# A change to a kernel

A Trainium2 kernel in raw Bass. Each change is traced through the code before it is run; then its result is given, and at the end why.

## The inputs

From the reference program:

~~~python
kernel_name = 'mk_gnn_preln_d2_gnn_r8_8da96c'
~~~

The reference program's inputs, by name, type and shape:

~~~text
x: float32 [1250, 512]
src: int32 [21250]
dst: int32 [21250]
edge_attr_20: float32 [21250, 20]
edge_attr_3: float32 [21250, 3]
edge_weight: float32 [21250]
L0_gnn_W_in2f_s: float32 [128, 128]
L0_gnn_W_in2f_v: float32 [128, 128]
L0_gnn_Wf1: float32 [20, 128]
L0_gnn_bf1: float32 [128]
L0_gnn_Wf2: float32 [128, 768]
L0_gnn_bf2: float32 [768]
L0_gnn_W1_s: float32 [256, 128]
L0_gnn_W1_v: float32 [256, 128]
L0_gnn_W2_s: float32 [128, 128]
L0_gnn_W2_v: float32 [128, 128]
L1_gnn_W1: float32 [128, 512]
L1_gnn_b1: float32 [128]
L1_gnn_W2: float32 [64, 128]
L1_gnn_b2: float32 [64]
L1_gnn_Wd1: float32 [128, 64]
L1_gnn_bd1: float32 [128]
L1_gnn_Wd2: float32 [256, 128]
L1_gnn_bd2: float32 [256]
L1_gnn_Wd3: float32 [512, 256]
L1_gnn_bd3: float32 [512]
~~~

## The kernel

This version passes the check below. Parts that the changes do not touch are left out, as marked.

~~~python
from contextlib import ExitStack
import numpy as np
import concourse.bass as bass
import concourse.mybir as mybir
F32 = mybir.dt.float32
BF16 = mybir.dt.bfloat16
F16 = mybir.dt.float16
I32 = mybir.dt.int32
U32 = mybir.dt.uint32
ALU = mybir.AluOpType
ACT = mybir.ActivationFunctionType
AX_X = mybir.AxisListType.X
P = 128
N = 1250
NB = (N + P - 1) // P
NPAD = NB * P
LAST = N - (NB - 1) * P
E = 21250
EP, EC = 125, 170
SW = 64
SB = NPAD // SW
HALF = NPAD // 2
GT = 3
GROUPS = 62
NT = GROUPS * GT
assert NT >= (E + SB * (P - 1)) // P and GROUPS % 2 == 0
NTX = NT + 2 * GT
D = 512
C = 128
RBF = 20
RW = 32
CO, SRCL, KEYS, KEYD, DST = 20, 24, 25, 26, 27
NOBODY = 2000.0
Y0 = float(1.0 / np.sqrt(4.0 * np.pi))
Y1 = float(np.sqrt(3.0 / (4.0 * np.pi)))
EPS = 1e-5
SORT_UNROLL = 10
def gnn_kernel(nc, a, out):
    ctx = ExitStack()
    with ctx:
        def sem(name):
            return ctx.enter_context(nc.semaphore(name))
        def keep(name, shape, dt):
            return ctx.enter_context(nc.sbuf_tensor(name, shape, dt))
        rec_dram = nc.dram_tensor("rec_dram", [E + 1, RW], F32).ap()
        node_dram = nc.dram_tensor("node_dram", [NPAD, D], F32).ap()
        AGG = keep("AGG", [P, SB, D], F32)
        AT = keep("AT", [P, SB, HALF], F32)
        X = keep("X", [P, NB, D], F32)
        EIDX = keep("EIDX", [P, NTX], U32)
        FLUSH = keep("FLUSH", [1, NT + 1], I32)
        BLOCK = keep("BLOCK", [1, NT + 1], I32)
        ident = keep("ident", [P, P], F32)
        onesf = keep("onesf", [P, P], F32)
        w2p = keep("w2p", [P, 4, C], F32)
        bias3 = keep("bias3", [3, D], BF16)
        ones3 = keep("ones3", [3, P], BF16)
        wf1 = keep("wf1", [GT * RW, GT, C], F32)
        bf1c = keep("bf1c", [P, 1], F32)
        w1s = keep("w1s", [P, 2, C], F32)
        w1v = keep("w1v", [P, 2, C], F32)
        w2s = keep("w2s", [P, C], F32)
        w2v = keep("w2v", [P, C], F32)
        w1T = keep("w1T", [P, 4, P], F32)
        w2T = keep("w2T", [P, SW], F32)
        wd1T = keep("wd1T", [P, P], F32)
        wd2T = keep("wd2T", [P, 2 * P], F32)
        wd3T = keep("wd3T", [P, 2, D], F32)
        b1c = keep("b1c", [P, 1], F32)
        b2c = keep("b2c", [P, 1], F32)
        bd1c = keep("bd1c", [P, 1], F32)
        bd2c = keep("bd2c", [P, 2], F32)
        bd3r = keep("bd3r", [P, D], F32)
        epsc = keep("epsc", [P, 1], F32)
        halfc = keep("halfc", [P, 1], F32)
        iota64 = keep("iota64", [P, SW], F32)
        iotah = keep("iotah", [P, HALF], F16)
        prologue(nc, a, locals())
        edge_loop(nc, locals())
        epilogue(nc, out, locals())
def spread(ap, axis, n):
    shape = list(ap.shape)
    shape[axis] = n
    return ap.broadcast_to(shape)
class Chain:
    def __init__(self, engine, semaphore):
        self.engine, self.semaphore, self.count = engine, semaphore, 0
    def link(self, instruction):
        self.count += 1
        instruction.then_inc(self.semaphore, 1)
        self.engine.wait_ge(self.semaphore, self.count)
def prologue(nc, a, k):
    AGG, AT, X, EIDX, FLUSH = k["AGG"], k["AT"], k["X"], k["EIDX"], k["FLUSH"]
# ... lines 94 to 96 left out
    with ExitStack() as ctx:
        def sb(name, shape, dt):
            return ctx.enter_context(nc.sbuf_tensor("sort_" + name, shape, dt))
        def ps(name, shape, dt=F32):
            return ctx.enter_context(nc.psum_tensor("sort_" + name, shape, dt))
        def sem(name):
            return ctx.enter_context(nc.semaphore("sort_" + name))
        REC = sb("REC", [EP, EC, RW], F32)
        rec0 = sb("rec0", [1, RW], F32)
        srci = sb("srci", [EP, EC], I32)
        dsti = sb("dsti", [EP, EC], I32)
        tmpi = sb("tmpi", [EP, EC], I32)
        dirs = sb("dirs", [EP, EC, 3], F32)
        rcut = sb("rcut", [EP, EC], F32)
# ... lines 111 to 114 left out
        lane = sb("lane", [EP, EC], F32)
        tile = sb("tile", [EP, EC], F32)
        MASK = AT[0:EP, :, 0:EC]
        scanflat = AGG[:, :, :].rearrange("p b d -> p (b d)")[0:EP, 0:SB * EC]
        SCAN = scanflat.rearrange("p (b c) -> p b c", b=SB)
        zeros = sb("zeros", [EP, 2 * NTX], BF16)
        le = AGG[0:1, :, :].rearrange("p b d -> p (b d)")[:, 0:(NT + 1) * (SB - 1)].rearrange("p (t b) -> p t b", b=SB - 1)
        cum = sb("cum", [EP, SB], F32)
        cumx = sb("cumx", [EP, SB], F32)
        cnt = sb("cnt", [EP, SB], F32)
        adj = sb("adj", [EP, SB], F32)
        nti = sb("nti", [P, SB], I32)
        ntf = sb("ntf", [P, SB], F32)
        incl = sb("incl", [P, SB], F32)
        excl = sb("excl", [P, SB], F32)
        tcol = sb("tcol", [1, NT + 1], F32)
        blkt = sb("blkt", [1, NT + 2], F32)
        neq = sb("neq", [1, NT + 1], F32)
        upper = sb("upper", [P, P], F32)
        iotab = sb("iotab", [P, SB], F32)
        iotal = sb("iotal", [P, P], BF16)
        iotat = sb("iotat", [P, NTX], BF16)
        colno = sb("colno", [P, EC], F32)
        partno = sb("partno", [P, 1], F32)
        RING = SORT_UNROLL
        lhot = sb("lhot", [EP, RING, P], BF16)
        thot = sb("thot", [EP, RING, 2, NTX], BF16)
        eidf = sb("eidf", [P, NTX], F32)
        win = sb("win", [P, 2, C], F32)
        w1raw = sb("w1raw", [P, D], F32)
        w2raw = sb("w2raw", [SW, P], F32)
        wd1raw = sb("wd1raw", [P, 2, SW], F32)
        wd2raw = sb("wd2raw", [P, 2, P], F32)
        wd3raw = sb("wd3raw", [P, 4, 2 * P], F32)
        wf2raw = sb("wf2raw", [P, D], F32)
        bf2r = sb("bf2r", [3, D], F32)
        bhi = sb("bhi", [3, D], BF16)
# ... lines 152 to 158 left out
        shift = sb("shift", [P, NB], F32)
        spare = AGG[:, :, :].rearrange("p b d -> p (b d)")[:, SB * EC + EC:]
        H = spare[:, 0:2 * D].rearrange("p (i d) -> p i d", i=2)
        sq = spare[0:EP, 2 * D:2 * D + 3 * EC].rearrange("p (c i) -> p c i", i=3)
        HT = sb("HT", [P, 2, 4, P], F32)
        GS = sb("GS", [P, 2, D], F32)
# ... lines 165 to 207 left out
        def _(sp):
            sp.dma_start(srci[:, :], a["src"].rearrange("(p c) -> p c", p=EP)).then_inc(s_edges, 16)
            sp.dma_start(dsti[:, :], a["dst"].rearrange("(p c) -> p c", p=EP)).then_inc(s_edges, 16)
            sp.dma_start(dirs[:, :, :], a["edge_attr_3"].rearrange("(p c) i -> p c i", p=EP)).then_inc(s_dirs, 16)
            sp.dma_start(rcut[:, :], a["edge_weight"].rearrange("(p c) -> p c", p=EP)).then_inc(s_dirs, 16)
            sp.wait_ge(s_xzero, 1)
            sp.dma_start(X[:, 0:NB - 1, :],
                         a["x"][0:(NB - 1) * P, :].rearrange("(b p) d -> p b d", p=P)).then_inc(s_x, 16)
            sp.dma_start(X[0:LAST, NB - 1, :], a["x"][(NB - 1) * P:N, :]).then_inc(s_x, 16)
            for i, name in enumerate(("W_in2f_s", "W_in2f_v")):
                sp.dma_start(win[:, i, :], a["L0_gnn_" + name]).then_inc(s_raw, 16)
            sp.dma_start(w1raw[:, :], a["L1_gnn_W1"]).then_inc(s_raw, 16)
            sp.dma_start(w2raw[:, :], a["L1_gnn_W2"]).then_inc(s_raw, 16)
            for i in range(2):
                sp.dma_start(wd1raw[:, i, :], a["L1_gnn_Wd1"]).then_inc(s_raw, 16)
            sp.dma_start(wd2raw[:, :, :], a["L1_gnn_Wd2"].rearrange("(j p) n -> p j n", p=P)).then_inc(s_raw, 16)
            sp.dma_start(wd3raw[:, :, :], a["L1_gnn_Wd3"].rearrange("(j p) n -> p j n", p=P)).then_inc(s_raw, 16)
            sp.dma_start(wf2raw[:, :], a["L0_gnn_Wf2"][:, 0:D]).then_inc(s_raw, 16)
            for i in range(3):
                sp.dma_start(bf2r[i:i + 1, :], a["L0_gnn_bf2"][0:D].rearrange("(o n) -> o n", o=1)).then_inc(s_raw, 16)
            sp.wait_ge(s_rec, 1)
            sp.dma_start(rec_dram[1:E + 1, :].rearrange("(p c) w -> p c w", p=EP), REC[:, :, :]).then_inc(s_recs, 16)
            sp.dma_start(rec_dram[0:1, :], rec0[:, :]).then_inc(s_recs, 16)
            for b in range(NB):
                sp.wait_ge(s_gc, b + 1)
                sp.dma_start(node_dram[b * P:(b + 1) * P, :], GS[:, b % 2, :]).then_inc(s_gout[b % 2], 16)
            for i in range(2):
                sp.wait_ge(s_gout[i], 16 * (NB // 2))
            sp.wait_ge(s_recs, 32)
        @block.scalar
        def _(act):
            act.dma_start(REC[:, :, 0:RBF], a["edge_attr_20"].rearrange("(p c) w -> p c w", p=EP)).then_inc(s_attr, 16)
            n = 0
            act.wait_ge(s_xzero, 2)
            for i in range(GT):
                act.dma_start(wf1[RW * i:RW * i + RBF, i, :], a["L0_gnn_Wf1"]).then_inc(s_weights, 16)
            act.dma_start(k["bf1c"][:, :], a["L0_gnn_bf1"].rearrange("(p o) -> p o", o=1)).then_inc(s_weights, 16)
            for w, name in ((k["w1s"], "W1_s"), (k["w1v"], "W1_v")):
                act.dma_start(w[:, :, :], a["L0_gnn_" + name].rearrange("(f k) c -> f k c", k=2)).then_inc(s_weights, 16)
            for w, name in ((k["w2s"], "W2_s"), (k["w2v"], "W2_v")):
                act.dma_start(w[:, :], a["L0_gnn_" + name]).then_inc(s_weights, 16)
            act.dma_start(k["b1c"][:, :], a["L1_gnn_b1"].rearrange("(p o) -> p o", o=1)).then_inc(s_weights, 16)
            for i in range(2):
                act.dma_start(k["b2c"][SW * i:SW * i + SW, :],
                              a["L1_gnn_b2"].rearrange("(p o) -> p o", o=1)).then_inc(s_weights, 16)
            act.dma_start(k["bd1c"][:, :], a["L1_gnn_bd1"].rearrange("(p o) -> p o", o=1)).then_inc(s_weights, 16)
            for i in range(2):
                act.dma_start(k["bd2c"][:, i:i + 1],
                              a["L1_gnn_bd2"][P * i:P * i + P].rearrange("(p o) -> p o", o=1)).then_inc(s_weights, 16)
            act.dma_start(k["bd3r"][:, :], spread(a["L1_gnn_bd3"].rearrange("(o n) -> o n", o=1), 0, P)).then_inc(s_weights, 16)
            act.wait_ge(s_norm2, 1)
            act.activation(norm[:, :], gain[:, :], ACT.Sqrt).then_inc(s_norm, 1)
            act.wait_ge(s_var, 1)
            act.wait_ge(s_const, 1)
            act.activation(std[:, :], mv[:, :, 1], ACT.Sqrt, bias=k["epsc"][:, 0:1]).then_inc(s_std, 1)
            act.wait_ge(s_ln, 1)
            def normalise(b):
                if b >= 2:
                    act.wait_ge(s_ht, b - 1)
                act.activation(H[:, b % 2, :], X[:, b, :], ACT.Relu, bias=shift[:, b:b + 1],
                               scale=rstd[:, b:b + 1]).then_inc(s_h, 1)
            normalise(0)
            for b in range(NB):
                if b + 1 < NB:
                    normalise(b + 1)
                act.wait_ge(s_ht, b + 1)
                act.copy(HT[:, b % 2, :, :].rearrange("p c n -> p (c n)"), psT[:, b % 2, :]).then_inc(s_htc, 1)
                act.wait_ge(s_g, b + 1)
                if b >= 2:
                    act.wait_ge(s_gout[b % 2], 16 * (b // 2))
                act.mul(GS[:, b % 2, :], psG[:, b % 2, :], float(C) ** -0.5).then_inc(s_gc, 1)
            for n, dst in enumerate((k["w1T"][:, :, :].rearrange("p c n -> p (c n)"), None,
                                     k["wd3T"][:, 0, :], k["wd3T"][:, 1, :])):
                act.wait_ge(s_wt, n + 1)
                if dst is not None:
                    act.copy(dst, psW[:, :]).then_inc(s_wtc, 1)
                else:
                    act.copy(k["w2T"][:, :], psW[:, 0:SW])
                    act.copy(k["wd1T"][:, :], psW[:, P:2 * P])
                    act.copy(k["wd2T"][:, :], psW[:, 2 * P:4 * P]).then_inc(s_wtc, 1)
            act.wait_ge(s_weights, 16 * 15)
        @block.gpsimd
        def _(pool):
            chain = Chain(pool, p_chain)
            pool.memset(X[:, NB - 1, :], 0.0).then_inc(s_xzero, 1)
            pool.memset(wf1[:, :, :], 0.0).then_inc(s_xzero, 1)
            pool.memset(k["epsc"][:, :], EPS)
            pool.memset(k["halfc"][:, :], 0.5)
            pool.memset(zeros[:, :], 0.0)
            pool.memset(ones3[:, :], 1.0)
            pool.memset(REC[:, :, DST + 1:RW], 0.0)
            chain.link(pool.memset(rec0[:, :], 0.0))
            chain.link(pool.memset(rec0[:, SRCL:KEYD + 1], NOBODY))
            pool.iota(iotab[:, :], [[1, SB]], base=0, channel_multiplier=0, allow_small_or_imprecise_dtypes=True)
            pool.iota(iotal[:, :], [[1, P]], base=0, channel_multiplier=0, allow_small_or_imprecise_dtypes=True)
            pool.iota(iotat[:, :], [[1, NTX]], base=0, channel_multiplier=0, allow_small_or_imprecise_dtypes=True)
            pool.iota(colno[:, :], [[1, EC]], base=1, channel_multiplier=0, allow_small_or_imprecise_dtypes=True)
            pool.iota(partno[:, :], [[0, 1]], base=0, channel_multiplier=1, allow_small_or_imprecise_dtypes=True)
            pool.iota(tcol[:, :], [[1, NT + 1]], base=0, channel_multiplier=0, allow_small_or_imprecise_dtypes=True)
            pool.iota(k["iota64"][:, :], [[1, SW]], base=0, channel_multiplier=0, allow_small_or_imprecise_dtypes=True)
            pool.iota(k["iotah"][:, :], [[1, HALF]], base=0, channel_multiplier=0, allow_small_or_imprecise_dtypes=True)
            chain.link(pool.memset(onesf[:, :], 1.0))
            chain.link(pool.affine_select(out=ident[:, :], in_=onesf[:, :], compare_op=ALU.is_equal, fill=0.0, base=0,
                                          pattern=[[-1, P]], channel_multiplier=1))
            pool.affine_select(out=upper[:, :], in_=onesf[:, :], compare_op=ALU.is_ge, fill=0.0, base=-1,
                               pattern=[[1, P]], channel_multiplier=-1).then_inc(s_const, 1)
            pool.wait_ge(s_const, 1)
            pool.sem_inc(s_iden, 1)
            pool.wait_ge(s_pos, 1)
            pool.memset(AT[:, :, :], 0.0).then_inc(p_zero, 1)
            pool.wait_ge(s_le, 1)
            pool.wait_ge(s_ht, NB)
            pool.memset(AGG[:, :, :], 0.0).then_inc(p_zero, 1)
            pool.wait_ge(p_zero, 2)
        @block.vector
        def _(dve):
# ... lines 324 to 328 left out
            link(dve.tensor_scalar(tmpi[:, :], srci[:, :], SW - 1, None, ALU.bitwise_and))
            dve.tensor_scalar(hi[:, :], dsti[:, :], float(HALF), None, ALU.is_ge).then_inc(v_chain, 1)
            chain.count += 1
            dve.tensor_copy(REC[:, :, SRCL], tmpi[:, :]).then_inc(v_chain, 1)
# ... lines 333 to 354 left out
            dve.wait_ge(s_dirs, 32)
            link(dve.tensor_tensor(sq, dirs[:, :, :], dirs[:, :, :], ALU.mult))
            dve.tensor_reduce(gain[:, :], sq, AX_X, ALU.add).then_inc(s_norm2, 1)
            dve.wait_ge(s_tot, 1)
            link(dve.tensor_scalar(nti[:, :], psC[:, SB:2 * SB], float(P - 1), None, ALU.add))
            link(dve.tensor_scalar(nti[:, :], nti[:, :], 7, None, ALU.logical_shift_right))
            link(dve.tensor_copy(ntf[:, :], nti[:, :]))
            link(dve.tensor_tensor_scan(incl[:, :], ntf[:, :], onesf[:, 0:SB], 0.0, ALU.add, ALU.mult))
            link(dve.tensor_tensor(excl[:, :], incl[:, :], ntf[:, :], ALU.subtract))
            link(dve.tensor_tensor(adj[:, :], psC[0:EP, 0:SB], cumx[:, :], ALU.subtract))
            link(dve.scalar_tensor_tensor(out=adj[:, :], in0=excl[0:EP, :], scalar=float(P), in1=adj[:, :],
                                          op0=ALU.mult, op1=ALU.add))
            link(dve.tensor_tensor(SCAN, SCAN,
                                   spread(adj[:, :].rearrange("p (b o) -> p b o", o=1), 2, EC), ALU.add))
            link(dve.tensor_tensor(SCAN, SCAN, MASK, ALU.mult))
            link(dve.tensor_reduce(lane[:, :], SCAN.rearrange("p b c -> p c b"), AX_X, ALU.add))
            link(dve.tensor_scalar(tmpi[:, :], lane[:, :], -1.0, None, ALU.add))
            link(dve.tensor_scalar(dsti[:, :], tmpi[:, :], 7, None, ALU.logical_shift_right))
            link(dve.tensor_copy(tile[:, :], dsti[:, :]))
            link(dve.tensor_scalar(tmpi[:, :], tmpi[:, :], P - 1, None, ALU.bitwise_and))
            dve.tensor_copy(lane[:, :], tmpi[:, :]).then_inc(s_pos, 1)
            dve.wait_ge(s_pos, 1)
            dve.wait_ge(s_norm, 1)
            link(dve.reciprocal(norm[:, :], norm[:, :]))
            link(dve.scalar_tensor_tensor(out=gain[:, :], in0=norm[:, :], scalar=Y1, in1=rcut[:, :],
                                          op0=ALU.mult, op1=ALU.mult))
            dve.wait_ge(s_attr, 16)
            for i in range(3):
                link(dve.tensor_tensor(REC[:, :, CO + 1 + i], dirs[:, :, i], gain[:, :], ALU.mult))
            dve.tensor_scalar(REC[:, :, CO], rcut[:, :], Y0, None, ALU.mult).then_inc(s_rec, 1)
            dve.wait_ge(s_std, 1)
            link(dve.reciprocal(rstd[:, :], std[:, :]))
            dve.scalar_tensor_tensor(out=shift[:, :], in0=mv[:, :, 0], scalar=-1.0, in1=rstd[:, :],
                                     op0=ALU.mult, op1=ALU.mult).then_inc(s_ln, 1)
            link(dve.tensor_tensor(le, spread(tcol[:, :].rearrange("p (t o) -> p t o", o=1), 2, SB - 1),
                                   spread(incl[0:1, 0:SB - 1].rearrange("p (o b) -> p o b", o=1), 1, NT + 1), ALU.is_ge))
            link(dve.tensor_reduce(blkt[:, 1:NT + 2], le, AX_X, ALU.add))
            dve.sem_inc(s_le, 1)
            link(dve.tensor_scalar(blkt[:, 0:1], blkt[:, 1:2], 0.0, None, ALU.add))
            link(dve.memset(blkt[:, NT + 1:NT + 2], float(SB)))
            link(dve.tensor_tensor(neq[:, :], blkt[:, 0:NT + 1], blkt[:, 1:NT + 2], ALU.not_equal))
            dve.tensor_copy(FLUSH[:, :], neq[:, :])
            dve.tensor_copy(k["BLOCK"][:, :], blkt[:, 0:NT + 1])
            dve.wait_ge(s_raw, 16 * 12)
            dve.tensor_copy(w2p[:, :, :].rearrange("p (k h) f -> p h f k", k=2),
                            wf2raw[:, :].rearrange("p (h f k) -> p h f k", h=2, k=2))
            link(dve.tensor_copy(bsum[:, :].rearrange("p (k h f) -> p h f k", k=2, h=2),
                                 bf2r[:, :].rearrange("p (h f k) -> p h f k", h=2, k=2)))
            link(dve.tensor_copy(bhi[:, :], bsum[:, :]))
            link(dve.tensor_tensor(bres[:, :], bsum[:, :], bhi[:, :], ALU.subtract))
            link(dve.tensor_copy(bmid[:, :], bres[:, :]))
            link(dve.tensor_tensor(bres[:, :], bres[:, :], bmid[:, :], ALU.subtract))
            link(dve.tensor_scalar(bsum[:, :], bhi[:, :], ident[0:3, 0:1], None, ALU.mult))
            link(dve.scalar_tensor_tensor(out=bsum[:, :], in0=bmid[:, :], scalar=ident[0:3, 1:2], in1=bsum[:, :],
                                          op0=ALU.mult, op1=ALU.add))
            link(dve.scalar_tensor_tensor(out=bias3[:, :], in0=bres[:, :], scalar=ident[0:3, 2:3], in1=bsum[:, :],
                                          op0=ALU.mult, op1=ALU.add))
            dve.wait_ge(s_weights, 16 * 15)
            dve.tensor_scalar(k["w1s"][:, 0, :], k["w1s"][:, 0, :], float(2 * C) ** -0.5, None, ALU.mult)
            dve.tensor_scalar(k["w1s"][:, 1, :], k["w1s"][:, 1, :], float(6 * C) ** -0.5, None, ALU.mult)
            dve.tensor_scalar(k["w1v"][:, :, :], k["w1v"][:, :, :], float(2 * C) ** -0.5, None, ALU.mult)
            dve.tensor_scalar(k["w2s"][:, :], k["w2s"][:, :], float(C) ** -0.5, None, ALU.mult)
            link(dve.tensor_scalar(k["w2v"][:, :], k["w2v"][:, :], float(C) ** -0.5, None, ALU.mult))
            with dve.Fori(0, EC // SORT_UNROLL) as i:
                for u in range(SORT_UNROLL):
                    c = SORT_UNROLL * i + u
                    r = u
                    if u % (RING // 2) == 0:
                        dve.wait_ge(s_hotfree, 2 * i + u // (RING // 2) + 1)
                    dve.tensor_scalar(lhot[:, r, :], iotal[0:EP, :], lane[:, bass.ds(c, 1)], None, ALU.is_equal)
                    dve.tensor_scalar(thot[:, r, 0, :], iotat[0:EP, :], tile[:, bass.ds(c, 1)], partno[0:EP, :],
                                      ALU.is_equal, ALU.mult)
                    dve.tensor_scalar(thot[:, r, 1, :], iotat[0:EP, :], tile[:, bass.ds(c, 1)],
                                      colno[0:EP, bass.ds(c, 1)], ALU.is_equal, ALU.mult).then_inc(s_hot, 1)
            dve.wait_ge(s_perm, 1)
            link(dve.tensor_scalar(eidf[:, :], psE[:, 0:NTX], float(EC), None, ALU.mult))
            link(dve.tensor_tensor(EIDX[:, :], psE[:, NTX:2 * NTX], eidf[:, :], ALU.add))
        @block.tensor
        def _(pe):
# ... lines 434 to 466 left out
            for n, job in enumerate(jobs):
# ... lines 468 to 471 left out
                last.then_inc(s_wt, 1)
            pe.matmul(psE[:, 0:2 * NTX], zeros[0:1, 0:P], zeros[0:1, 0:2 * NTX], start=True, stop=False,
                      skip_group_check=True).then_inc(s_hotfree, 2)
            with pe.Fori(0, EC // SORT_UNROLL) as i:
                for u in range(SORT_UNROLL):
                    r = u
                    pe.wait_ge(s_hot, SORT_UNROLL * i + u + 1)
                    mm = pe.matmul(psE[:, 0:2 * NTX], lhot[:, r, :], thot[:, r, :, :].rearrange("p k t -> p (k t)"),
                                   start=False, stop=False, skip_group_check=True)
                    if (r + 1) % (RING // 2) == 0:
                        mm.then_inc(s_hotfree, 1)
            pe.matmul(psE[:, 0:2 * NTX], zeros[0:1, 0:P], zeros[0:1, 0:2 * NTX], start=False, stop=True,
                      skip_group_check=True).then_inc(s_perm, 1)
def edge_loop(nc, k):
    AGG, AT, EIDX, FLUSH, BLOCK = k["AGG"], k["AT"], k["EIDX"], k["FLUSH"], k["BLOCK"]
    ident, w2p, bias3, ones3, wf1, bf1c = k["ident"], k["w2p"], k["bias3"], k["ones3"], k["wf1"], k["bf1c"]
    halfc, iota64, iotah = k["halfc"], k["iota64"], k["iotah"]
    rec_dram, node_dram = k["rec_dram"], k["node_dram"]
    UN = 2 * GT
    with ExitStack() as ctx:
        def sb(name, shape, dt):
            return ctx.enter_context(nc.sbuf_tensor("loop_" + name, shape, dt))
        def ps(name, shape, dt=F32):
            return ctx.enter_context(nc.psum_tensor("loop_" + name, shape, dt))
        def sem(name):
            return ctx.enter_context(nc.semaphore("loop_" + name))
        stage = sb("stage", [P, 2, GT], U32)
        rec = sb("rec", [P, 2, GT, RW], F32)
        node = sb("node", [P, 2, GT, D], F32)
        fT = sb("fT", [GT * RW, P], F32)
        absz = sb("absz", [P, GT * P], F32)
        expz = sb("expz", [P, GT * P], F32)
        logz = sb("logz", [P, GT * P], F32)
        relz = sb("relz", [P, GT * P], F32)
        h = sb("h", [P, 2, GT * P], F32)
        hot = sb("hot", [P, 2, GT, SW], F32)
        shot = sb("shot", [P, 2, GT, 4, SW], F32)
        khot = sb("khot", [P, 2, GT, P], BF16)
        dhot = sb("dhot", [P, 2, GT, HALF], BF16)
        prod = sb("prod", [P, 2, 8, C], F32)
        zrow = sb("zrow", [1, D], BF16)
        psW = ps("psW", [P, 2, D])
        psZ = ps("psZ", [P, D])
        psF = ps("psF", [P, D])
        psA = ps("psA", [P, D])
        psN = ps("psN", [P, 2, D])
        staged = sem("staged")
        rec_in = [sem(f"rec_in{q}") for q in range(2)]
        node_in = [sem(f"node_in{q}") for q in range(2)]
        rec_turned = sem("rec_turned")
# ... lines 522 to 532 left out
        prod_done = sem("prod_done")
        summed = sem("summed")
        copied = sem("copied")
        flushed = sem("flushed")
        zeroed = sem("zeroed")
        pool_turn = sem("pool_turn")
        block = ctx.enter_context(nc.Block())
        @block.gpsimd
        def _(pool):
            def gather_rec(q):
                for j in range(GT):
                    pool.indirect_dma_start(out=rec[:, q, j, :], out_offset=None, in_=rec_dram,
                                            in_offset=bass.IndirectOffsetOnAxis(ap=stage[:, q, j:j + 1], axis=0)
                                            ).then_inc(rec_in[q], 16)
            def gather_node(q):
                for j in range(GT):
                    pool.indirect_dma_start(out=node[:, q, j, :], out_offset=None, in_=node_dram,
                                            in_offset=bass.IndirectOffsetOnAxis(
                                                ap=rec[:, q, j, DST:DST + 1].bitcast(U32), axis=0)
                                            ).then_inc(node_in[q], 16)
            pool.wait_ge(staged, 1)
            gather_rec(0)
            pool.wait_ge(staged, 2)
            gather_rec(1)
            pool.wait_ge(rec_in[0], 16 * GT)
            gather_node(0)
            with pool.Fori(0, GROUPS // 2) as i:
                for q in range(2):
                    s = 2 * i + q
                    pool.wait_ge(staged, s + 3)
                    pool.wait_ge(keys_ready, s + 1)
                    pool.wait_ge(shot_ready, s + 1)
                    pool.wait_ge(rec_turned, s + 1)
                    pool.wait_ge(node_in[q], 16 * GT * (i + 1))
                    pool.sem_inc(pool_turn, 1)
                    gather_rec(q)
                    pool.wait_ge(rec_in[1 - q], 16 * GT * (i + 1 + q))
                    pool.wait_ge(prod_done, GT * s + 1)
                    pool.sem_inc(pool_turn, 1)
                    gather_node(1 - q)
            for q in range(2):
                pool.wait_ge(rec_in[q], 16 * GT * (GROUPS // 2 + 1))
            pool.wait_ge(node_in[0], 16 * GT * (GROUPS // 2 + 1))
        @block.scalar
        def _(act):
            def attributes():
                for j in range(GT):
                    rows = slice(RW * j, RW * j + RBF)
                    last = act.copy(fT[rows, :], psF[rows, 0:P])
                last.then_inc(fT_ready, 1)
            def soften(n):
                act.wait_ge(z_ready, n + 1)
                act.wait_ge(h_ready, n + 1)
                act.activation(absz[:, :], psZ[:, 0:GT * P], ACT.Abs, bias=bf1c[:, 0:1]).then_inc(abs_done, 1)
                act.activation(relz[:, :], psZ[:, 0:GT * P], ACT.Relu, bias=bf1c[:, 0:1]).then_inc(z_used, 1)
                act.wait_ge(abs_done, n + 1)
                act.activation(expz[:, :], absz[:, :], ACT.Exp, scale=-1.0).then_inc(exp_done, 1)
                act.wait_ge(exp_done, n + 1)
                act.activation(logz[:, :], expz[:, :], ACT.Ln, bias=halfc[:, 0:1], scale=0.5).then_inc(soft_done, 1)
            def factors(q, n):
                act.wait_ge(hot_ready, n + 1)
                for j in range(GT):
                    for c in range(4):
                        last = act.activation(shot[:, q, j, c, :], hot[:, q, j, :], ACT.Copy,
                                              scale=rec[:, q, j, CO + c:CO + c + 1])
                last.then_inc(shot_ready, 1)
            act.wait_ge(zeroed, 2)
            act.wait_ge(rec_turned, 1)
            attributes()
            soften(0)
            factors(0, 0)
            act.wait_ge(rec_turned, 2)
            act.wait_ge(z_ready, 1)
            attributes()
            with act.Fori(0, GROUPS // 2) as i:
                for q in range(2):
                    s = 2 * i + q
                    soften(s + 1)
                    act.wait_ge(summed, GT * s + 1)
                    factors(1 - q, s + 1)
                    act.wait_ge(rec_turned, s + 3)
                    attributes()
        @block.vector
        def _(dve):
            def number(q, n):
                dve.tensor_copy(stage[:, q, :], EIDX[:, bass.ds(GT * n, GT)]).then_inc(staged, 1)
            def hots(q, n):
                dve.tensor_tensor(hot[:, q, :, :], spread(iota64[:, :].rearrange("p (o w) -> p o w", o=1), 1, GT),
                                  spread(rec[:, q, :, SRCL:SRCL + 1], 2, SW), ALU.is_equal).then_inc(hot_ready, 1)
                for j in range(GT):
                    dve.tensor_scalar(khot[:, q, j, :], iotah[:, 0:P], rec[:, q, j, KEYS:KEYS + 1], None, ALU.is_equal)
                    last = dve.tensor_scalar(dhot[:, q, j, :], iotah[:, :], rec[:, q, j, KEYD:KEYD + 1], None,
                                             ALU.is_equal)
                last.then_inc(keys_ready, 1)
            def hidden(q, n, free=None):
                dve.wait_ge(soft_done, n + 1)
                dve.wait_ge(z_used, n + 1)
                dve.tensor_tensor(h[:, q, :], relz[:, :], logz[:, :], ALU.add).then_inc(h_ready, 1)
            def products(q, j, r):
                xs = spread(node[:, q, j, 0:C].rearrange("p (o f) -> p o f", o=1), 1, 2)
                dve.tensor_tensor(prod[:, r, 0:2, :], psW[:, r, 0:2 * C].rearrange("p (k f) -> p k f", k=2), xs, ALU.mult)
                xv = spread(node[:, q, j, C:D].rearrange("p (i o f) -> p i o f", i=3, o=1), 2, 2)
                wv = spread(psW[:, r, 2 * C:4 * C].rearrange("p (o k f) -> p o k f", o=1, k=2), 1, 3)
                dve.tensor_tensor(prod[:, r, 2:8, :].rearrange("p (i k) f -> p i k f", k=2), wv, xv,
                                  ALU.mult).then_inc(prod_done, 1)
            def flush(t):
                dve.wait_ge(summed, t + 1)
                v = dve.value_load(FLUSH[0:1, bass.ds(t, 1)], min_val=0, max_val=1)
                with dve.If(v > 0):
                    b = dve.value_load(BLOCK[0:1, bass.ds(t, 1)], min_val=0, max_val=SB - 1)
                    dve.tensor_copy(AGG[:, bass.ds(b, 1), :].rearrange("p o d -> p (o d)"), psA[:, :])
                    dve.tensor_copy(AT[:, bass.ds(b, 1), 0:D].rearrange("p o d -> p (o d)"), psN[:, 0, :])
                    dve.tensor_copy(AT[:, bass.ds(b, 1), D:HALF].rearrange("p o d -> p (o d)"),
                                    psN[:, 1, 0:HALF - D]).then_inc(copied, 1)
                    dve.wait_ge(copied, t + 1)
                    dve.memset(psA[:, :], 0.0)
                    dve.memset(psN[:, 0, :], 0.0)
                    dve.memset(psN[:, 1, 0:HALF - D], 0.0).then_inc(flushed, 1)
                with dve.Else():
                    dve.sem_inc(copied, 1)
                    dve.sem_inc(flushed, 1)
            dve.memset(zrow[:, :], 0.0).then_inc(zeroed, 1)
            dve.memset(fT[:, :], 0.0).then_inc(zeroed, 1)
            number(0, 0)
            number(1, 1)
            dve.sem_inc(prod_done, 1)
            dve.sem_inc(h_ready, 1)
            dve.wait_ge(rec_in[0], 16 * GT)
            hots(0, 0)
            hidden(0, 0)
            with dve.Fori(0, GROUPS // 2) as i:
                for q in range(2):
                    s = 2 * i + q
                    for j in range(GT):
                        u = GT * q + j
                        t = UN * i + u
                        if j == 0:
                            dve.wait_ge(rec_in[q], 16 * GT * (i + 1))
                            number(q, s + 2)
                            dve.wait_ge(node_in[q], 16 * GT * (i + 1))
                        dve.wait_ge(w_ready, t + 1)
                        products(q, j, u % 2)
                        flush(t)
                        if j == 0:
                            dve.wait_ge(rec_in[1 - q], 16 * GT * (i + 1 + q))
                            dve.wait_ge(shot_ready, s + 1)
                            hots(1 - q, s + 1)
                        if j == 1:
                            hidden(1 - q, s + 1)
            flush(NT)
        @block.tensor
        def _(pe):
            def turn(q):
                pe.transpose(psF[0:GT * RW, 0:P], rec[:, q, :, :].rearrange("p j w -> p (j w)"),
                             ident[:, :]).then_inc(rec_turned, 1)
            def z():
                for j in range(GT):
                    last = pe.matmul(psZ[:, P * j:P * (j + 1)], wf1[:, j, :], fT[:, :], start=True, stop=True)
                last.then_inc(z_ready, 1)
            def filter_(q, j, r):
                pe.matmul(psW[:, r, :], ones3[:, :], bias3[:, :], start=True, stop=False)
                pe.matmul(psW[:, r, :], h[:, q, P * j:P * (j + 1)], w2p[:, :, :].rearrange("p k f -> p (k f)"),
                          start=False, stop=True).then_inc(w_ready, 1)
            def open_sums(start, stop):
                pe.matmul(psA[:, :], zrow[:, 0:P], zrow[:, :], start=start, stop=stop, skip_group_check=True)
                pe.matmul(psN[:, 0, :], zrow[:, 0:P], zrow[:, :], start=start, stop=stop, skip_group_check=True)
                return pe.matmul(psN[:, 1, 0:HALF - D], zrow[:, 0:P], zrow[:, 0:HALF - D], start=start, stop=stop,
                                 skip_group_check=True)
            def add(dst, left, right):
                return pe.matmul(dst, left, right, start=False, stop=False, skip_group_check=True)
            def sums(q, j, r):
                def to(kind):
                    return psA[:, SW * kind:SW * (kind + 1)]
                add(to(0), prod[:, r, 0, :], shot[:, q, j, 0, :])
                for i in range(3):
                    add(to(2 + i), prod[:, r, 1, :], shot[:, q, j, 1 + i, :])
                for i in range(3):
                    add(to(1), prod[:, r, 2 + 2 * i, :], shot[:, q, j, 1 + i, :])
                    add(to(5 + i), prod[:, r, 3 + 2 * i, :], shot[:, q, j, 0, :])
                add(psN[:, 0, :], khot[:, q, j, :], dhot[:, q, j, 0:D])
                add(psN[:, 1, 0:HALF - D], khot[:, q, j, :], dhot[:, q, j, D:HALF]).then_inc(summed, 1)
            pe.wait_ge(zeroed, 2)
            open_sums(True, False).then_inc(summed, 1)
            pe.wait_ge(rec_in[0], 16 * GT)
            turn(0)
            pe.wait_ge(fT_ready, 1)
            z()
            pe.wait_ge(rec_in[1], 16 * GT)
            turn(1)
            pe.wait_ge(h_ready, 2)
            filter_(0, 0, 0)
            with pe.Fori(0, GROUPS // 2) as i:
                for q in range(2):
                    s = 2 * i + q
                    for j in range(GT):
                        u = GT * q + j
                        t = UN * i + u
                        if j == 0:
                            pe.wait_ge(fT_ready, s + 2)
# ... lines 732 to 740 left out
                        pe.wait_ge(prod_done, t + 2)
                        pe.wait_ge(flushed, t + 1)
                        sums(q, j, u % 2)
                        if j == GT - 1:
                            pe.wait_ge(rec_in[q], 16 * GT * (i + 2))
                            pe.wait_ge(fT_ready, s + 2)
                            turn(q)
            pe.wait_ge(flushed, NT + 1)
            open_sums(False, True)
def epilogue(nc, out, k):
    AGG, AT, X, ident, onesf = k["AGG"], k["AT"], k["X"], k["ident"], k["onesf"]
# ... lines 752 to 754 left out
    COLS = [(0, 512), (512, 512), (1024, 256)]
    HCOLS = [(0, 512), (512, HALF - 512)]
    with ExitStack() as ctx:
        def sb(name, shape, dt):
            return ctx.enter_context(nc.sbuf_tensor("end_" + name, shape, dt))
        def ps(name, shape, dt=F32):
            return ctx.enter_context(nc.psum_tensor("end_" + name, shape, dt))
        def sem(name):
            return ctx.enter_context(nc.semaphore("end_" + name))
        ST = sb("ST", [P, NPAD], F32)
        VT = sb("VT", [P, 3, NPAD], F32)
# ... lines 766 to 772 left out
        H = sb("H2", [P, 2, D], F32)
# ... lines 774 to 778 left out
        YO = sb("YO", [P, 2, D], F32)
        agg = AGG[:, :, :].rearrange("p b d -> p (b d)")
        HT = agg[:, 0:4 * NPAD].rearrange("p (c n) -> p c n", c=4)
# ... lines 782 to 787 left out
        Z = absS[:, 0:HALF]
        SC = relS[:, :]
        psA = [ps(f"psA{i}", [P, D]) for i in range(4)]
# ... lines 791 to 832 left out
        def _(sp):
            sp.wait_ge(g1c, NB)
            for par in range(2):
                for hf in range(2):
                    sp.dma_start(G1[SW * hf:SW * hf + SW, par::2, :], N1[SW * par:SW * par + SW, :, :]).then_inc(g1d, 16)
            sp.wait_ge(g2z, 1)
            sp.wait_ge(g2c, NB)
            for par in range(2):
                for hf in range(2):
                    sp.dma_start(G2[SW * hf:SW * hf + SW, par::2, SW * hf:SW * hf + SW],
                                 N2[SW * par:SW * par + SW, :, :]).then_inc(g2d, 16)
            for b in range(NB):
                sp.wait_ge(y3c, b + 1)
                rows = P if b < NB - 1 else LAST
                sp.dma_start(out[b * P:b * P + rows, :], YO[0:rows, b % 2, :]).then_inc(s_out[b % 2], 16)
            for i in range(2):
                sp.wait_ge(s_out[i], 16 * (NB // 2))
        @block.gpsimd
        def _(pool):
            pool.wait_ge(mm1, 12)
            pool.memset(G2, 0.0).then_inc(g2z, 1)
        @block.tensor
        def _(pe):
            def sums(kind, c0, n):
                return AGG[:, c0 // SW:(c0 + n) // SW, SW * kind:SW * (kind + 1)]
            n = 0
            for c0, w in COLS:
                for o in range(4):
# ... lines 861 to 864 left out
                    pe.matmul(psA[n % 4][:, 0:w], left[:, 0, :], sums(even, c0, w), start=True, stop=False)
                    pe.matmul(psA[n % 4][:, 0:w], left[:, 1, :], sums(odd, c0, w), start=False, stop=True).then_inc(mm1, 1)
                    n += 1
            pe.wait_ge(ev1, 12)
# ... lines 869 to 906 left out
            for b in range(SB):
                for hf in range(2):
                    rows = slice(SW * hf, SW * hf + SW)
                    for m, (c0, w) in enumerate(HCOLS):
                        last = pe.matmul(psA[2 * hf + m][:, 0:w], G1[rows, b, :], AT[rows, b, c0:c0 + w],
                                         start=(b == 0), stop=(b == SB - 1))
            last.then_inc(l1m, 1)
# ... lines 914 to 919 left out
            for b in range(SB):
                for m, (c0, w) in enumerate(HCOLS):
                    last = pe.matmul(psA[m][:, 0:w], G2[:, b, :], AT[:, b, c0:c0 + w], start=(b == 0), stop=(b == SB - 1))
            last.then_inc(l2m, 1)
            pe.wait_ge(zc, 1)
# ... lines 925 to 931 left out
            for c0, w in COLS:
                for m in range(2):
                    if n >= 4:
                        pe.wait_ge(y2c, n - 3)
                    pe.matmul(psA[n % 4][:, 0:w], wd2T[:, P * m:P * m + P], Y1T[:, c0:c0 + w], start=True,
                              stop=True).then_inc(y2m, 1)
                    n += 1
            pe.wait_ge(y2c, 6)
            for b in range(NB):
                if b >= 4:
                    pe.wait_ge(y3c, b - 3)
                cols = slice(b * P, (b + 1) * P)
                pe.matmul(psB[b % 4][:, :], Y2T[:, 0, cols], wd3T[:, 0, :], start=True, stop=False)
                pe.matmul(psB[b % 4][:, :], Y2T[:, 1, cols], wd3T[:, 1, :], start=False, stop=True).then_inc(y3m, 1)
        @block.scalar
        def _(act):
            chain = Chain(act, a_chain)
            n = 0
            for c0, w in COLS:
                for o in range(4):
                    act.wait_ge(mm1, n + 1)
                    dst = relS[:, c0:c0 + w] if o == 0 else VT[:, o - 1, c0:c0 + w]
                    act.copy(dst, psA[n % 4][:, 0:w]).then_inc(ev1, 1)
                    n += 1
            act.wait_ge(ev1, 12)
            chain.link(act.activation(absS[:, :], relS[:, :], ACT.Abs))
            chain.link(act.activation(absS[:, :], absS[:, :], ACT.Exp, scale=-1.0))
            chain.link(act.activation(absS[:, :], absS[:, :], ACT.Ln, bias=halfc[:, 0:1], scale=0.5))
            act.activation(relS[:, :], relS[:, :], ACT.Relu).then_inc(ev1, 1)
            act.wait_ge(deg_mm, 1)
            for hf in range(2):
                for m, (c0, w) in enumerate(HCOLS):
                    act.activation(dinv[:, HALF * hf + c0:HALF * hf + c0 + w], psA[2 * hf + m][:, 0:w],
                                   ACT.Sqrt).then_inc(sqrt_ok, 1)
            act.wait_ge(var_ok, 1)
            act.activation(std[:, :], mv[:, :, 1], ACT.Sqrt, bias=epsc[:, 0:1]).then_inc(std_ok, 1)
            act.wait_ge(ln_ok, 1)
            def normalise(b):
                if b >= 2:
                    act.wait_ge(tr, b - 1)
                act.activation(H[:, b % 2, :], X[:, b, :], ACT.Relu, bias=shift[:, b:b + 1],
                               scale=rstd[:, b:b + 1]).then_inc(h_ok, 1)
            normalise(0)
# ... lines 975 to 985 left out
            for hf in range(2):
                for c0, w in HCOLS:
                    act.wait_ge(l1v, n + 1)
                    at = HALF * hf + c0
                    act.activation(H1T[:, at:at + w], SC[:, at:at + w], ACT.Relu, bias=b1c[:, 0:1]).then_inc(l1c, 1)
                    n += 1
# ... lines 992 to 994 left out
            act.wait_ge(l2v, 1)
            act.activation(Z, SC[:, 0:HALF], ACT.Identity, bias=b2c[:, 0:1]).then_inc(zc, 1)
            n = 0
            for hf in range(2):
                for m, (c0, w) in enumerate(HCOLS):
                    act.wait_ge(y1m, n + 1)
                    at = HALF * hf + c0
                    act.activation(Y1T[:, at:at + w], psB[2 * hf + m][:, 0:w], ACT.Relu, bias=bd1c[:, 0:1]).then_inc(y1c, 1)
                    n += 1
# ... lines 1004 to 1011 left out
        def _(dve):
            chain = Chain(dve, v_chain)
            for b in range(SB):
                hf = b * SW // HALF
                rows = slice(SW * hf, SW * hf + SW)
                col = b * SW - HALF * hf
                last = dve.tensor_tensor(AT[rows, b, col:col + SW], AT[rows, b, col:col + SW], ident[rows, rows], ALU.add)
            chain.link(last)
            dve.tensor_reduce(dsum[:, :], AT[:, :, :].rearrange("p b n -> p n b"), AX_X, ALU.add).then_inc(deg_ok, 1)
            dve.wait_ge(ev1, 13)
            dve.tensor_tensor(ST[:, :], relS[:, :], absS[:, :], ALU.add).then_inc(softS, 1)
            dve.wait_ge(sqrt_ok, 4)
            dve.reciprocal(dinv[:, :], dinv[:, :]).then_inc(dinv_ok, 1)
            for b in range(NB):
                dve.wait_ge(mm2, b + 1)
                dve.tensor_tensor(X[:, b, 0:C], psB[b % 2][:, 0:C], X[:, b, 0:C], ALU.add)
                xv = X[:, b, C:D].rearrange("p (d i) -> p i d", i=3)
                dve.tensor_tensor(xv, psB[b % 2][:, C:D].rearrange("p (i d) -> p i d", i=3), xv, ALU.add).then_inc(x_new, 1)
                dve.wait_ge(x_new, b + 1)
                last = dve.bn_stats(stats[:, b, :], X[:, b, :])
            chain.link(last)
            for b in range(NB):
                last = dve.bn_aggr(mv[:, b, :], stats[:, b, :])
            last.then_inc(var_ok, 1)
            dve.wait_ge(std_ok, 1)
            chain.link(dve.reciprocal(rstd[:, :], std[:, :]))
            dve.scalar_tensor_tensor(out=shift[:, :], in0=mv[:, :, 0], scalar=-1.0, in1=rstd[:, :],
                                     op0=ALU.mult, op1=ALU.mult).then_inc(ln_ok, 1)
            dve.wait_ge(col_mm, 1)
            dve.tensor_copy(dcol[:, :], psA[0][:, 0:NB]).then_inc(col_ok, 1)
            dve.wait_ge(h_ok, NB)
            chain.link(dve.tensor_tensor(X[:, :, :], X[:, :, :],
                                         spread(bd3r[:, :].rearrange("p (o d) -> p o d", o=1), 1, NB), ALU.add))
            dve.wait_ge(l1m, 1)
            for hf in range(2):
                for m, (c0, w) in enumerate(HCOLS):
                    at = HALF * hf + c0
                    dve.tensor_tensor(SC[:, at:at + w], psA[2 * hf + m][:, 0:w], dinv[:, at:at + w],
                                      ALU.mult).then_inc(l1v, 1)
            dve.wait_ge(l2m, 1)
            dve.wait_ge(l1c, 4)
            for hf in range(2):
                rows = slice(SW * hf, SW * hf + SW)
                for m, (c0, w) in enumerate(HCOLS):
                    at = HALF * hf + c0
                    last = dve.tensor_tensor(SC[rows, c0:c0 + w], psA[m][rows, 0:w], dinv[rows, at:at + w], ALU.mult)
            last.then_inc(l2v, 1)
            for b in range(NB):
                dve.wait_ge(y3m, b + 1)
                if b >= 2:
                    dve.wait_ge(s_out[b % 2], 16 * (b // 2))
                dve.tensor_tensor(YO[:, b % 2, :], psB[b % 4][:, :], X[:, b, :], ALU.add).then_inc(y3c, 1)
_INS = ["x", "src", "dst", "edge_attr_20", "edge_attr_3", "edge_weight",
        "L0_gnn_W_in2f_s", "L0_gnn_W_in2f_v", "L0_gnn_Wf1", "L0_gnn_bf1", "L0_gnn_Wf2", "L0_gnn_bf2",
# ... lines 1066 to 1068 left out
def kernel(**inputs):
# ... lines 1070 to 1075 left out
    for name in _INS:
        v = _np.ascontiguousarray(inputs[name])
        arrays[f"in_{name}_dram"] = v
        args[name] = nc.dram_tensor(f"in_{name}_dram", v.shape, _mybir.dt.from_np(v.dtype), kind="ExternalInput").ap()
    out = nc.dram_tensor("out_0_dram", (N, D), _mybir.dt.float32, kind="ExternalOutput").ap()
# ... lines 1081 to 1084 left out
~~~

## The check

Each version is built for the chip and then run in the instruction-level simulator with its race detector on. The run must end, and the outputs must be finite and agree with the reference within bounds. A version can fail by a data race, a semaphore race, a deadlock, NaN or inf, wrong values, a read of memory that it has not written, or a refusal by the build. The simulator fills memory that was never written with NaN and refuses most reads of bytes that still belong to an earlier tile.

## Change 1, to the kernel above

~~~diff
--- before.py
+++ after.py
@@ -24,7 +24,7 @@
 GROUPS = 62
 NT = GROUPS * GT
 assert NT >= (E + SB * (P - 1)) // P and GROUPS % 2 == 0
-NTX = NT + 2 * GT
+NTX = NT + 3 * GT
 D = 512
 C = 128
 RBF = 20
@@ -34,6 +34,7 @@
 Y0 = float(1.0 / np.sqrt(4.0 * np.pi))
 Y1 = float(np.sqrt(3.0 / (4.0 * np.pi)))
 EPS = 1e-5
+UN = 2 * GT
 SORT_UNROLL = 10
 def gnn_kernel(nc, a, out):
     ctx = ExitStack()
@@ -48,7 +49,7 @@
         AT = keep("AT", [P, SB, HALF], F32)
         X = keep("X", [P, NB, D], F32)
         EIDX = keep("EIDX", [P, NTX], U32)
-        FLUSH = keep("FLUSH", [1, NT + 1], I32)
+        FLUSH = keep("FLUSH", [1, NT // UN], I32)
         BLOCK = keep("BLOCK", [1, NT + 1], I32)
         ident = keep("ident", [P, P], F32)
         onesf = keep("onesf", [P, P], F32)
@@ -130,6 +131,8 @@
         tcol = sb("tcol", [1, NT + 1], F32)
         blkt = sb("blkt", [1, NT + 2], F32)
         neq = sb("neq", [1, NT + 1], F32)
+        bits = sb("bits", [1, NT // UN, UN], F32)
+        mask = sb("mask", [1, NT // UN], F32)
         upper = sb("upper", [P, P], F32)
         iotab = sb("iotab", [P, SB], F32)
         iotal = sb("iotal", [P, P], BF16)
@@ -393,7 +396,12 @@
             link(dve.tensor_scalar(blkt[:, 0:1], blkt[:, 1:2], 0.0, None, ALU.add))
             link(dve.memset(blkt[:, NT + 1:NT + 2], float(SB)))
             link(dve.tensor_tensor(neq[:, :], blkt[:, 0:NT + 1], blkt[:, 1:NT + 2], ALU.not_equal))
-            dve.tensor_copy(FLUSH[:, :], neq[:, :])
+            for u in range(UN):
+                last = dve.tensor_scalar(bits[:, :, u], neq[:, 0:NT].rearrange("p (i u) -> p i u", u=UN)[:, :, u],
+                                         float(1 << u), None, ALU.mult)
+            link(last)
+            link(dve.tensor_reduce(mask[:, :], bits[:, :, :], AX_X, ALU.add))
+            dve.tensor_copy(FLUSH[:, :], mask[:, :])
             dve.tensor_copy(k["BLOCK"][:, :], blkt[:, 0:NT + 1])
             dve.wait_ge(s_raw, 16 * 12)
             dve.tensor_copy(w2p[:, :, :].rearrange("p (k h) f -> p h f k", k=2),
@@ -487,7 +495,6 @@
     ident, w2p, bias3, ones3, wf1, bf1c = k["ident"], k["w2p"], k["bias3"], k["ones3"], k["wf1"], k["bf1c"]
     halfc, iota64, iotah = k["halfc"], k["iota64"], k["iotah"]
     rec_dram, node_dram = k["rec_dram"], k["node_dram"]
-    UN = 2 * GT
     with ExitStack() as ctx:
         def sb(name, shape, dt):
             return ctx.enter_context(nc.sbuf_tensor("loop_" + name, shape, dt))
@@ -596,6 +603,7 @@
                         last = act.activation(shot[:, q, j, c, :], hot[:, q, j, :], ACT.Copy,
                                               scale=rec[:, q, j, CO + c:CO + c + 1])
                 last.then_inc(shot_ready, 1)
+            act.preload_act_table_set("natural_log_exp_and_others")
             act.wait_ge(zeroed, 2)
             act.wait_ge(rec_turned, 1)
             attributes()
@@ -635,19 +643,20 @@
                 wv = spread(psW[:, r, 2 * C:4 * C].rearrange("p (o k f) -> p o k f", o=1, k=2), 1, 3)
                 dve.tensor_tensor(prod[:, r, 2:8, :].rearrange("p (i k) f -> p i k f", k=2), wv, xv,
                                   ALU.mult).then_inc(prod_done, 1)
-            def flush(t):
+            def empty(t):
+                b = dve.value_load(BLOCK[0:1, bass.ds(t, 1)], min_val=0, max_val=SB - 1)
+                dve.tensor_copy(AGG[:, bass.ds(b, 1), :].rearrange("p o d -> p (o d)"), psA[:, :])
+                dve.tensor_copy(AT[:, bass.ds(b, 1), 0:D].rearrange("p o d -> p (o d)"), psN[:, 0, :])
+                dve.tensor_copy(AT[:, bass.ds(b, 1), D:HALF].rearrange("p o d -> p (o d)"),
+                                psN[:, 1, 0:HALF - D]).then_inc(copied, 1)
+                dve.wait_ge(copied, t + 1)
+                dve.memset(psA[:, :], 0.0)
+                dve.memset(psN[:, 0, :], 0.0)
+                dve.memset(psN[:, 1, 0:HALF - D], 0.0).then_inc(flushed, 1)
+            def flush(t, ended):
                 dve.wait_ge(summed, t + 1)
-                v = dve.value_load(FLUSH[0:1, bass.ds(t, 1)], min_val=0, max_val=1)
-                with dve.If(v > 0):
-                    b = dve.value_load(BLOCK[0:1, bass.ds(t, 1)], min_val=0, max_val=SB - 1)
-                    dve.tensor_copy(AGG[:, bass.ds(b, 1), :].rearrange("p o d -> p (o d)"), psA[:, :])
-                    dve.tensor_copy(AT[:, bass.ds(b, 1), 0:D].rearrange("p o d -> p (o d)"), psN[:, 0, :])
-                    dve.tensor_copy(AT[:, bass.ds(b, 1), D:HALF].rearrange("p o d -> p (o d)"),
-                                    psN[:, 1, 0:HALF - D]).then_inc(copied, 1)
-                    dve.wait_ge(copied, t + 1)
-                    dve.memset(psA[:, :], 0.0)
-                    dve.memset(psN[:, 0, :], 0.0)
-                    dve.memset(psN[:, 1, 0:HALF - D], 0.0).then_inc(flushed, 1)
+                with dve.If(ended > 0):
+                    empty(t)
                 with dve.Else():
                     dve.sem_inc(copied, 1)
                     dve.sem_inc(flushed, 1)
@@ -658,6 +667,7 @@
             dve.sem_inc(prod_done, 1)
             dve.sem_inc(h_ready, 1)
             dve.wait_ge(rec_in[0], 16 * GT)
+            number(0, 2)
             hots(0, 0)
             hidden(0, 0)
             with dve.Fori(0, GROUPS // 2) as i:
@@ -666,20 +676,22 @@
                     for j in range(GT):
                         u = GT * q + j
                         t = UN * i + u
+                        if u == 0:
+                            ends = dve.value_load(FLUSH[0:1, bass.ds(i, 1)], min_val=0, max_val=(1 << UN) - 1)
                         if j == 0:
-                            dve.wait_ge(rec_in[q], 16 * GT * (i + 1))
-                            number(q, s + 2)
                             dve.wait_ge(node_in[q], 16 * GT * (i + 1))
                         dve.wait_ge(w_ready, t + 1)
                         products(q, j, u % 2)
-                        flush(t)
                         if j == 0:
                             dve.wait_ge(rec_in[1 - q], 16 * GT * (i + 1 + q))
                             dve.wait_ge(shot_ready, s + 1)
                             hots(1 - q, s + 1)
+                            number(1 - q, s + 3)
                         if j == 1:
                             hidden(1 - q, s + 1)
-            flush(NT)
+                        flush(t, (ends >> u) & 1)
+            dve.wait_ge(summed, NT + 1)
+            empty(NT)
         @block.tensor
         def _(pe):
             def turn(q):
@@ -953,6 +965,7 @@
                     dst = relS[:, c0:c0 + w] if o == 0 else VT[:, o - 1, c0:c0 + w]
                     act.copy(dst, psA[n % 4][:, 0:w]).then_inc(ev1, 1)
                     n += 1
+            act.preload_act_table_set("natural_log_exp_and_others")
             act.wait_ge(ev1, 12)
             chain.link(act.activation(absS[:, :], relS[:, :], ACT.Abs))
             chain.link(act.activation(absS[:, :], absS[:, :], ACT.Exp, scale=-1.0))
~~~

### Trace

1. Hunks in diff order.
 - `NTX` goes from 192 to 195. It touches `EIDX`, `zeros`, `iotat`, `thot`, `eidf` and the columns of `psE`.
 - `UN = 6` moves to module level.
 - `FLUSH` shrinks from 187 to 31 words. `bits` [1,31,6] and `mask` [1,31] are new.
 - The prologue packs six flags of `neq` into one word.
 - `preload_act_table_set` is added on the scalar engine in two places.
 - `flush` is split into `empty(t)` and `flush(t, ended)`.
 - `number(0, 2)` is added before the loop.
 - In the vector loop, `FLUSH` is loaded once per trip. The wait on `rec_in[q]` and `number(q, s + 2)` go, `number(1 - q, s + 3)` comes after `hots`, and `flush` moves from just after `products` to after `hots` and `hidden`.
 - The tail becomes a wait for `summed` and `empty(NT)`.

2. Width 195. `psE[:, 0:2 * NTX]` is 390 fp32, or 1560 bytes, inside a 2 KiB bank. `iotat` in BF16 counts to 194, exact below 256. An odd row length puts `thot[:, r, 1, :]` on a 2-byte boundary, which is legal for bf16 and costs only speed. Columns 186 to 194 match no edge, so they stay 0 from the `zeros` matmul, and index 0 is the row of `rec0`.

3. Space. Growth is `EIDX` 12, `zeros` 12, `iotat` 6, `thot` 120, `eidf` 12, `bits` 744 and `mask` 124, less 624 for `FLUSH`: 406 bytes. Several prologue buffers are declared in left-out lines, so the total cannot be formed exactly. The growth is small and nothing printed shows an overflow.

4. Packing. Is every flag preserved? `neq[:, 0:NT]` is 186 = 31 * 6, so word `i` holds flags 6i..6i+5 with weights 1..32. The sum is at most 63, exact in F32 and in I32. `neq` is linked before it is read. The six writes are disjoint, and `link(last)` stands before the reduce on the in-order vector engine. `link` on the reduce stands before the copy into `FLUSH`. Flag NT is dropped, but it was always 1: `blkt[NT]` counts at most 19 and is compared with `SB` = 20. The unconditional `empty(NT)` therefore agrees.

5. Decoding. `ends` is loaded at u = 0 for i = 0..30, within 31 words, and `(ends >> u) & 1` picks tile 6i+u. `empty` still reads `BLOCK[t]`, which has 187 words. Both branches raise `copied` and `flushed` by one; at the tail `copied` is 186 before and reaches 187 = NT+1. PE's `flushed` >= NT+1 is met.

6. Stage indices. May `stage` be overwritten too early? `number(0, 2)` follows `rec_in[0]` >= 48, when gather 0 has landed. At s, `number(1 - q, s + 3)` follows `dve.wait_ge(rec_in[1 - q], 16 * GT * (i + 1 + q))`, when group s+1 has landed. At s=0 that is `rec_in[1]` >= 48, then group 3 goes to slot 1. At s=31 (i=15, q=1) it is `rec_in[0]` >= 816 = 17 gathers, groups 0..32, then group 34 goes to slot 0. At s=61 it is `rec_in[0]` >= 1536 = 32 gathers, groups 0..62, then group 64 reads `EIDX[192:195]`, the last columns. `staged` is 3 before the loop and s+4 after trip s; the pool asks s+3 at s. No early overwrite and no starvation.

7. Table preload. It stands ahead of `Abs`/`Exp`/`Ln` work; the named set has both exp and ln by the Trainium skill's ScalarE page. It writes no kernel buffer.

8. Can the later `flush` deadlock? In trip s, `hots` waits `shot_ready` >= s+1, given by `factors` for group s in the scalar engine's trip s-1, which needs `summed` >= 3(s-1)+1, already allowed by earlier flushes. `hidden(1 - q, s + 1)` needs `soften(s + 1)`, which needs `z()` for that group. That call is in lines 732 to 740 (left out), apparently ahead of the sums wait. No cycle appears in the printed lines.

9. What went away with the move? The old order at j=0 was `products`, then `flush(t)` with `dve.wait_ge(summed, t + 1)`, then `hots`. At t = 3s that wait meant the sums through tile 3s-1 were complete. `hots(1 - q, s + 1)` writes `khot[:, 1-q]` and `dhot[:, 1-q]`. Their previous readers are the sums of group s-1, same slot, through `add(psN[:, 0, :], khot[:, q, j, :], dhot[:, q, j, 0:D])`. The last reader is tile 3s-1.

10. By hand at s=1 (q=1, i=0). DVE ends trip s=0 with `flush(2, ...)`, which waits `summed` >= 3: the opening plus tiles 0 and 1. It raises `flushed` to 3. Only then may PE pass `pe.wait_ge(flushed, t + 1)` at t=2 and begin `sums(0, 2, 0)`, which reads `khot[:, 0, 2, :]` and `dhot[:, 0, 2, :]`. DVE goes on to `node_in[1]` >= 48, `w_ready` >= 4, `products(1, 0, 1)`, `rec_in[0]` >= 96, `shot_ready` >= 2, and then `hots(0, 2)` writes slot 0 of `khot` and `dhot`.

11. Does any of those waits imply that sums of tile 2 are finished?
 - `w_ready` >= 4: a first `filter_(0, 0, 0)` precedes the loop, so filters run one tile ahead. Nothing printed after `sums` in the loop calls a filter, so tile 3's filter must be in the left-out lines before tile 2's `sums`. It completes ahead of them.
 - `shot_ready` >= 2: the only `summed` count waited for ahead of `factors(1, 1)` is 1.
 - `rec_in[0]` >= 96: the pool's trip 0 gather, waiting `keys_ready` 1, `shot_ready` 1, `rec_turned` 1 and `node_in[0]` 48.
 - `node_in[1]` >= 48: issued after `prod_done` >= 1.
 None reaches tile 2's `summed` increment (value 4).

12. Is `shot` or `prod` exposed as well? `factors` keeps `act.wait_ge(summed, GT * s + 1)`, covering `shot`. `products(t)` reuses the slot of tile t-2, and the preceding `flush(t - 1)` waited `summed` >= t, so `prod` is covered. Only `khot` and `dhot` lost their order, and this recurs at every s from 1 to 61.

13. Weighing. The vector write of `khot`/`dhot` and the PE read for tile 3s-1 both come after the same `flushed` increment, on independent engines with no semaphore between them. The values might come out right when PE finishes during `products`, but the pair is unordered on every schedule. Nothing else found fails earlier. The forecast is a data race on `khot`/`dhot`, first at s=1.

Verdict before the run: it fails with a data race (chance of passing: 5 in 100).

### Result

The version failed with a data race.

~~~text
RaceCondition: Single-core race (core 0)
WRITE(loop_khot) without proper synchronization with prior op READ(loop_khot) which is PE instruction #325, but this WRITE is only synchronized with PE instructions through #313.
Prior Instruction I-1531 :  PE Matmult out=[dt.float32@loop_psN_set+512:[[1024, 128], [1, 128]]] in=[dt.bfloat16@loop_dhot_set+1792:[[3840, 128], [1, 128]], dt.bfloat16@loop_khot_set+256:[[768, 128], [1, 128]]] start_tensor_calc=False stop_tensor_calc=False tile_size=(128, 128) tile_position=(0, 0)  update:S[loop_summed]++1
Current Instruction I-1225 : DVE TensorScalarPtr out=[dt.bfloat16@loop_khot_set+256:[[768, 128], [1, 128]]] in=[dt.float16@iotah_set:[[640, 128], [1, 128]], dt.float32@loop_rec_set+89:[[192, 128], [1, 1]]] op0=AluOpType.is_equal reverse0=False op1=AluOpType.bypass reverse1=False apply_transpose=False is_tensor_scalar_addr=False is_scalar_tensor_tensor=False is_tensor_tensor_scan=False negate_second_output=False 
~~~

## Trying a fix

Steps 9 to 11 found this. `loop_khot_set+256` is slot 0, `j` = 2; the read's `loop_dhot_set+1792` makes it tile 2's second `psN` matmul, PE #325. The DVE write, covered through #313, is `hots(0, 2)`. It needs `summed` >= `GT * s + 1` again.

~~~diff
--- before.py
+++ after.py
@@ -686,4 +686,5 @@
                             dve.wait_ge(rec_in[1 - q], 16 * GT * (i + 1 + q))
                             dve.wait_ge(shot_ready, s + 1)
+                            dve.wait_ge(summed, GT * s + 1)
                             hots(1 - q, s + 1)
                             number(1 - q, s + 3)
~~~

The opening gives `summed` one count and each tile one more, so `GT * s + 1` covers tile 3s-1, the last reader of that slot of `khot` and `dhot`. PE can get there: `flush` of tile 3s-1 and its products already precede the wait, so no printed cycle arises. No space is added. What remains is a fault hidden behind the first, in the table preload, the decoded flags or the left-out PE lines; none is visible. Chance of passing: 90 in 100.

The patched version passed the check.

The run confirms that a wait for `summed` >= `GT * s + 1` ahead of `hots` clears the race in the simulator; the patched version was not run on a chip. It cures the fault by a real order. It gives up the overlap of all of `hots`, `hot` included, with tile 3s-1's sums. Of these writes, only those of `khot` and `dhot` at `j` = 2 need the wait. By the code, writing only `khot` and `dhot` after the j = 0 `flush` would also do. The preloads were not tested alone.

## Why change 1 failed

The rule comes from the code: an overwrite of part of `khot` or `dhot` needs an order after the last PE read of the same bytes. For `j` = 2 of the slot that reader is tile 3s-1; for `j` = 0 and 1 it is tiles 3s-3 and 3s-2.

Before the change, `flush(t)` at j = 0 stood ahead of `hots`, and its `dve.wait_ge(summed, t + 1)` gave 3s+1. In the failing version the latest flush ahead of `hots` is that of tile 3s-1, which waits only for 3s. That covers the readers of `j` = 0 and 1 but not that of `j` = 2, the part that the message names.

A chip could be harmed too: the Trainium skill's architecture page says engines run in parallel and calls unsynced access to the same memory a real hazard. Wrong counts in `psN` are possible (not run).

The trace in hindsight. Step 9 decided it by asking what the moved wait had covered; steps 10 and 11 showed that `w_ready` >= 4, `shot_ready` >= 2, `rec_in[0]` >= 96 and `node_in[1]` >= 48 leave tile 2's sums uncovered. Recounted: 406 bytes of growth, 816 and 1536 for `rec_in[0]`, `summed` 3 against the needed 4.

Step 11 placed tile 3's filter in left-out lines ahead of `sums`. One `sums` call has 12 matmuls, the gap between #313 and #325, so #313 is likely the matmul that raises `w_ready`. Step 8's place for `z()` also rested on left-out lines. The patched version keeps the late `flush`, the packing, the stage indices and the preloads, and it passes the check with no deadlock. The message names `khot` only; `dhot` has the same missing order by the code, and the one added wait covers both.

To carry over. When a block containing a semaphore wait moves later past writes on the same engine, list the bytes that those writes reuse and recount whether the waits still ahead of each write, or another chain of order, cover the last read of its bytes.
